# A change to a kernel

A Trainium2 kernel in raw Bass. Each change is traced through the code before it is run; then its result is given, and at the end why.

## The inputs

The reference program's inputs, by name, type and shape:

~~~text
x: float32 [4, 256, 256]
ctx_2048: float32 [4, 256, 256]
itok_BxS_13_99985: int32 [4, 256]
L0_attn_Wq: float32 [256, 256]
L0_attn_Wk: float32 [256, 256]
L0_attn_Wv: float32 [256, 256]
L0_attn_Wo: float32 [256, 256]
L0_xattn_gamma: float32 []
L0_ffn_w_up: float32 [512, 256]
L0_ffn_w_down: float32 [256, 512]
L1_attn_Wq: float32 [256, 32, 64]
L1_attn_bq: float32 [32, 64]
L1_attn_Wk: float32 [256, 8, 64]
L1_attn_bk: float32 [8, 64]
L1_attn_Wv: float32 [256, 8, 64]
L1_attn_bv: float32 [8, 64]
L1_attn_Wo: float32 [32, 64, 256]
L1_attn_bo: float32 [256]
L1_attn_sinks: float32 [32]
L1_ffn_gate_w: float32 [32, 256]
L1_ffn_Wg: float32 [32, 256, 96]
L1_ffn_Wu: float32 [32, 256, 96]
L1_ffn_Wd: float32 [32, 96, 256]
L1_ffn_cWg: float32 [16, 256, 128]
L1_ffn_cWu: float32 [16, 256, 128]
L1_ffn_cWd: float32 [16, 128, 256]
~~~

## The kernel

This version passes the check below. Parts that the changes do not touch are left out, as marked.

~~~python
import numpy as np
import concourse.bass as bass
from concourse import mybir
from contextlib import ExitStack
F32 = mybir.dt.float32
F32R = mybir.dt.float32r
BF16 = mybir.dt.bfloat16
U32 = mybir.dt.uint32
ALU = mybir.AluOpType
ACT = mybir.ActivationFunctionType
AX = mybir.AxisListType
B, S, D = 4, 256, 256
P = 128
NT = B * S // P
KD = D // P
# ... lines 16 to 20 left out
NE, INTER = 32, 96
NC, CINTER = 16, 128
TOPK = 4
# ... lines 24 to 27 left out
def need(eng, sem, value):
    if not (isinstance(value, int) and value <= 0):
        eng.wait_ge(sem, value)
# ... lines 31 to 34 left out
        self.eng, self.sem, self.n = eng, sem, 0
    def link(self, ins):
        self.n += 1
        ins.then_inc(self.sem, 1)
        self.eng.wait_ge(self.sem, self.n)
# ... lines 40 to 42 left out
    def sb(self, name, shape, dt=F32):
        return self.stack.enter_context(self.nc.sbuf_tensor(name, shape, dt))
    def ps(self, name, shape, dt=F32):
        return self.stack.enter_context(self.nc.psum_tensor(name, shape, dt))
    spent = []
    def sem(self, name):
        sem = self.nc.alloc_semaphore(name)
        if self.passing:
            Store.spent.append(sem)
        return sem
# ... lines 53 to 60 left out
def attention(nc, consts, name, units, stage_q, stage_k, stage_v, out_of, *, width, pairs, mask=None, causal=False,
              scale=1.0, sinks_of=None):
    NB = units // 2
    with ExitStack() as stack:
        st = Store(nc, stack)
# ... lines 66 to 92 left out
        normed = st.sem(name + "_normed")
        turned = st.sem(name + "_turned")
# ... lines 95 to 100 left out
        ident = consts["ident"]
        block = stack.enter_context(nc.Block())
# ... lines 103 to 119 left out
        def _(pool):
            pool.memset(Vs[:], 0.0).then_inc(cleared, 1)
            for w in range(2):
                stage_k(pool, KM[:, w], w, w, 0).then_inc(staged_k, 1)
            def norm(k, u):
                pool.wait_ge(recip, k + 1)
                p = Pr[:, u % 4, :, 0:keys(u)]
                pool.tensor_tensor(p, p, rd[:, u % 4, :].unsqueeze(2).to_broadcast([P, 4, keys(u)]),
                                   ALU.mult).then_inc(normed, 1)
            def rounds(I, last_round):
                for u in range(4):
                    k = 4 * I + u
                    if u % 2 == 1 and not last_round:
                        pool.wait_ge(scored, k + 1)
                        hold(pool, passed_p)
                        stage_k(pool, KM[:, u // 2], 2 * I + 2 + u // 2, u // 2,
                                I + 1).then_inc(staged_k, 1)
                    norm(k, u)
            rounds(0, False)
            with pool.Fori(1, NB - 1) as I:
                rounds(I, False)
            rounds(NB - 1, True)
        @block.tensor
        def _(pe):
            def body(k, u, I):
# ... lines 145 to 156 left out
                if lags(k, u, I, 3) and (current(I) or u < 3):
                    v = (u - 3) % 4
                    pe.wait_ge(normed, k - 2)
# ... lines 160 to 165 left out
                    last.then_inc(turned, 1)
# ... lines 167 to 186 left out
        def _(act):
            def body(k, u, I):
                if lags(k, u, I, 3) and (current(I) or u < 3):
                    v = (u - 3) % 4
                    act.wait_ge(turned, k - 2)
                    need(act, mixed, k - 4)
                    n = keys(v) // P
                    nc.scalar.activation(PT[:, v % 2, 0:2, 0:n, :], psT[:, 0:2, 0:n, :],
                                         ACT.Copy).then_inc(copied_a, 1)
# ... lines 196 to 201 left out
                if current(I):
# ... lines 203 to 205 left out
                    for h in range(4):
                        src = Sm[:, u % 2, h, 0:n] if mask is not None else psS[:, u % 2, h, 0:n]
                        last = nc.scalar.activation(Pr[:, u, h, 0:n], src, ACT.Exp,
                                                    bias=nm[:, u, h:h + 1], scale=scale,
# ... lines 210 to 215 left out
        def _(dve):
            for w in range(2):
                stage_q(Qs[:, w], w, w, 0).then_inc(staged_q, 1)
            def body(k, u, I):
# ... lines 220 to 234 left out
                if before:
                    dve.wait_ge(expd, k)
                    if sinks_of is not None:
                        nc.vector.tensor_tensor(den[:, v, :], den[:, v, :], es[:, v, :],
                                                ALU.add).then_inc(summed, 1)
# ... lines 240 to 253 left out
                if current(I) and sinks_of is not None:
                    dve.wait_ge(maxed, 2 * k + 2)
                    nc.vector.tensor_tensor(sk[:, u, :], nm[:, u, :], sinks, ALU.add).then_inc(shifted, 1)
                if lags(k, u, I, 3) and (current(I) or u < 3):
                    v = (u - 3) % 4
                    dve.wait_ge(turned, k - 2)
# ... lines 260 to 272 left out
class Norm:
    def __init__(self, nc, consts, st, name):
# ... lines 275 to 284 left out
        self.normed = st.sem(name + "_normed")
    def begin(self, dve):
        self.chain = Chain(dve, self.chain_sem)
    def stat(self, t, last=None):
# ... lines 289 to 299 left out
    def root(self, act):
        act.wait_ge(self.has_var, 1)
        self.nc.scalar.activation(self.std[:, :], self.mv[:, :, 1], ACT.Sqrt,
                                  bias=self.eps[:, 0:1]).then_inc(self.has_std, 1)
    def apply(self, dve, out):
        dve.wait_ge(self.has_std, 1)
        self.chain.link(self.nc.vector.reciprocal(self.rstd[:, :], self.std[:, :]))
        for t in range(NT):
            self.nc.vector.tensor_scalar(out[:, t, :], self.R[:, t, :], self.mv[:, t, 0:1],
                                         self.rstd[:, t:t + 1], ALU.subtract,
                                         ALU.mult).then_inc(self.normed, 1)
def staggered(stages):
    for time in range(NT + len(stages) - 1):
        for s in reversed(range(len(stages))):
            if 0 <= time - s < NT and stages[s] is not None:
                stages[s](time - s)
# ... lines 316 to 319 left out
        self.scale = st.sb("w_scale", [P, 2])
def project_0(nc, c, XT, W0, QT, KT, V, WU, WD, ternary, loads):
    with ExitStack() as stack:
        st = Store(nc, stack)
        ps = st.ps("p0_ps", [P, 8, 512])
# ... lines 325 to 337 left out
        block = stack.enter_context(nc.Block())
        jobs = [(a, half, n) for a in range(2) for half in range(KD) for n in range(2)]
        @block.tensor
        def _(pe):
            for i, (a, half, n) in enumerate(jobs):
                pe.wait_ge(loads["w0" + "qk"[a]], 16)
                pe.wait_ge(loads["xT%d" % n], 16)
# ... lines 345 to 361 left out
            nc.tensor.matmul(ps[:, 0, 0:2], c["ones"], wabs[:, :], start=True, stop=True).then_inc(w_mean, 1)
# ... lines 363 to 393 left out
        def _(pool):
            for i, (a, half, n) in enumerate(jobs):
                pool.wait_ge(rot, 2 * (i + 1))
                out = (QT, KT)[a].rearrange("p (b h) s -> p b h s", h=KD)[:, 2 * n:2 * n + 2, half, :]
                pool.tensor_tensor(out, T1[:, i % 2, :].rearrange("p (b s) -> p b s", b=2),
                                   T2[:, i % 2, :].rearrange("p (b s) -> p b s", b=2),
                                   ALU.add).then_inc(roped, 1)
        @block.scalar
        def _(act):
            for t in range(NT):
                act.wait_ge(v_made, t + 1)
                out = V.rearrange("p (b g) k c -> p b g k c", g=4)[:, t // 2, :, t % 2, :]
                nc.scalar.activation(out, ps[:, 4 + t % 4, 0:D].rearrange("p (g c) -> p g c", g=4),
                                     ACT.Copy).then_inc(v_kept, 1)
def output_norm(nc, c, name, X, product, tiles_in=None):
    with ExitStack() as stack:
        st = Store(nc, stack)
        ps = st.ps(name + "_ps", [P, 4, 512])
        ln = Norm(nc, c, st, name)
        made = st.sem(name + "_made")
        taken = st.sem(name + "_taken")
        block = stack.enter_context(nc.Block())
        @block.tensor
        def _(pe):
            for t in range(NT):
                need(pe, taken, t - 3)
                product(pe, ps[:, t % 4, 0:D], t).then_inc(made, 1)
        @block.vector
        def _(dve):
            ln.begin(dve)
            for t in range(NT):
                dve.wait_ge(made, t + 1)
                nc.vector.tensor_tensor(ln.R[:, t, :], ps[:, t % 4, 0:D], X[:, t, :],
                                        ALU.add).then_inc(taken, 1)
                dve.wait_ge(taken, t + 1)
                ln.stat(t)
            ln.apply(dve, X)
        @block.scalar
        def _(act):
            ln.root(act)
def cross_norm(nc, c, X, Y, gamma):
    with ExitStack() as stack:
        st = Store(nc, stack)
        ln = Norm(nc, c, st, "lx")
        block = stack.enter_context(nc.Block())
        @block.vector
        def _(dve):
            ln.begin(dve)
            for t in range(NT):
                last = nc.vector.scalar_tensor_tensor(
                    out=ln.R[:, t, :], in0=Y[:, t, :], scalar=gamma[:, 0:1], in1=X[:, t, :],
                    op0=ALU.mult, op1=ALU.add)
            ln.chain.link(last)
            ln.stats_of(range(NT))
            ln.apply(dve, X)
        @block.scalar
        def _(act):
            ln.root(act)
def feed_forward_0(nc, c, X, HAD, ternary, loads):
    with ExitStack() as stack:
        st = Store(nc, stack)
        TU, TD, wsc = ternary.TU, ternary.TD, ternary.scale
        xt = st.sb("ff_xt", [P, KD, P])
# ... lines 457 to 471 left out
        sc = st.sb("ff_sc", [P, 2, NT])
        dq = st.sb("ff_dq", [P, 2, NT])
        psX = st.ps("ff_psX", [P, 512])
# ... lines 475 to 481 left out
        ln = Norm(nc, c, st, "ff")
# ... lines 483 to 485 left out
        ident, identb = c["ident"], c["identb"]
# ... lines 487 to 493 left out
        block = stack.enter_context(nc.Block())
        @block.tensor
        def _(pe):
            pe.wait_ge(loads["had"], 16)
            def x_turn(t):
# ... lines 499 to 502 left out
                last.then_inc(s["xT"], 1)
            def rotate(t):
                pe.wait_ge(s["xt"], t + 1)
# ... lines 506 to 544 left out
            def down(t):
# ... lines 546 to 550 left out
                last.then_inc(s["down"], 1)
# ... lines 552 to 554 left out
        def _(act):
            def keep_xt(t):
                act.wait_ge(s["xT"], t + 1)
                need(act, s["rot"], t)
                nc.scalar.activation(xt[:, :, :], psX[:, 0:D].rearrange("p (k t) -> p k t", k=KD),
                                     ACT.Copy).then_inc(s["xt"], 1)
            def round1(t):
                act.wait_ge(s["q1"], t + 1)
                need(act, s["q1T"], t)
                nc.scalar.activation(q1b[:, :], q1[:, :], ACT.Copy, bias=-MAGIC).then_inc(s["q1b"], 1)
            def keep_q1(t):
                act.wait_ge(s["q1T"], t + 1)
                need(act, s["up"], t)
                nc.scalar.activation(q1T[:, :, :], psQ[:, 0:D].rearrange("p (k t) -> p k t", k=KD),
                                     ACT.Copy).then_inc(s["q1Tc"], 1)
            def relu(t):
                act.wait_ge(s["up"], t + 1)
                nc.scalar.activation(hr[:, :], psU[:, :], ACT.Relu,
                                     scale=dq[:, 0, t:t + 1]).then_inc(s["hr"], 1)
# ... lines 574 to 576 left out
            def keep_h(t):
                act.wait_ge(s["hT"], t + 1)
                need(act, s["rot2"], t)
                nc.scalar.activation(hT[:, :, :], psH[:, :, :], ACT.Copy).then_inc(s["hTc"], 1)
            def keep_rot2(t):
                act.wait_ge(s["rot2"], t + 1)
                need(act, s["mixed"], t - 1)
                nc.scalar.activation(z[:, t % 2], psR2.rearrange("p (b n) -> p b n", b=4),
                                     ACT.Copy).then_inc(s["rot2c"], 1)
            def round2(t):
                act.wait_ge(s["q2"], t + 1)
                need(act, s["q2T"], t)
                nc.scalar.activation(q2b[:, :], q2[:, :], ACT.Copy, bias=-MAGIC).then_inc(s["q2b"], 1)
            def keep_q2(t):
                act.wait_ge(s["q2T"], t + 1)
                need(act, s["down"], t)
                nc.scalar.activation(q2T[:, :, :], psQ2[:, 0:I0].rearrange("p (k t) -> p k t", k=4),
                                     ACT.Copy).then_inc(s["q2Tc"], 1)
# ... lines 595 to 598 left out
        def _(pool):
            link = Chain(pool, s["pool"]).link
            def mix(t):
                pool.wait_ge(s["rot2c"], t + 1)
                need(pool, s["mixed"], t)
                r = t % 2
                pool.tensor_tensor(half[:, 0::2, :], z[:, r, 0::2, :], z[:, r, 1::2, :], ALU.add)
                link(pool.tensor_tensor(half[:, 1::2, :], z[:, r, 0::2, :], z[:, r, 1::2, :], ALU.subtract))
                need(pool, s["q2"], t - 1)
                pool.tensor_tensor(full[:, r, 0:2, :], half[:, 0:2, :], half[:, 2:4, :], ALU.add)
                pool.tensor_tensor(full[:, r, 2:4, :], half[:, 0:2, :], half[:, 2:4, :],
                                   ALU.subtract).then_inc(s["mixed"], 1)
            for t in range(NT):
                mix(t)
        @block.vector
        def _(dve):
            ln.begin(dve)
            link = ln.chain.link
            def quantise(jobs):
# ... lines 618 to 633 left out
                each(lambda i, t, src, out, norm, done: nc.vector.tensor_scalar(
                    out, out, -127.0, MAGIC, ALU.max, ALU.add).then_inc(s[done], 1))
# ... lines 636 to 647 left out
            def take(t):
                dve.wait_ge(s["down"], t + 1)
                nc.vector.scalar_tensor_tensor(out=ln.R[:, t, :], in0=psY[:, 0:D],
                                               scalar=dq[:, 1, t:t + 1], in1=X[:, t, :],
                                               op0=ALU.mult, op1=ALU.add).then_inc(s["taken"], 1)
                dve.wait_ge(s["taken"], t + 1)
# ... lines 654 to 659 left out
def project_1(nc, c, X, W1, BIAS, QT, KT, V, loads):
    CH = (NQ1 + 2 * NKV1) // 512
    with ExitStack() as stack:
        st = Store(nc, stack)
        xt = st.sb("p1_xt", [P, 2, KD, P])
# ... lines 665 to 668 left out
        ps = st.ps("p1_ps", [P, 2, 512])
        psX = st.ps("p1_psX", [P, 512])
        psT = st.ps("p1_psT", [P, 2, 2, 512])
        xT = st.sem("p1_xT")
# ... lines 673 to 678 left out
        turned = st.sem("p1_turned")
        kept = st.sem("p1_kept")
        block = stack.enter_context(nc.Block())
# ... lines 682 to 686 left out
        def _(pe):
            pe.wait_ge(loads["w1"], 16)
            def turn_x(t):
# ... lines 690 to 693 left out
                last.then_inc(xT, 1)
            def turn(r):
                t, ch = rotary[r]
                pe.wait_ge(roped, r + 1)
                need(pe, kept, r - 1)
                for j in range(4 if ch < 4 else 8):
                    last = nc.tensor.transpose(psT[:, r % 2, j // 4, (j % 4) * P:(j % 4 + 1) * P],
                                               qr[:, r % 2, j * P:(j + 1) * P], c["ident"][:, :])
                last.then_inc(turned, 1)
# ... lines 703 to 722 left out
        def _(act):
            def keep_x(t):
                act.wait_ge(xT, t + 1)
                need(act, made, (t - 1) * CH)
                nc.scalar.activation(xt[:, t % 2, :, :], psX[:, 0:D].rearrange("p (k t) -> p k t", k=KD),
                                     ACT.Copy).then_inc(xk, 1)
            keep_x(0)
            for r, (t, ch) in enumerate(rotary):
                if ch == 2 and t + 1 < NT:
                    keep_x(t + 1)
                act.wait_ge(turned, r + 1)
                at = slice((t % 2) * P, (t % 2 + 1) * P)
# ... lines 735 to 746 left out
        def _(dve):
            def sum_up(r):
# ... lines 749 to 751 left out
                need(dve, turned, r - 1)
                if ch < 4:
                    nc.vector.tensor_tensor(qr[:, r % 2, 0:512], T1[:, r % 2, :], T2[:, r % 2, :],
                                            ALU.add).then_inc(roped, 1)
                else:
                    dup = qr[:, r % 2, :].rearrange("p (v a d) -> p v a d", v=HKV, a=2)
                    for a in range(2):
                        last = nc.vector.tensor_tensor(
                            dup[:, :, a, :], T1[:, r % 2, :].rearrange("p (v d) -> p v d", v=HKV),
                            T2[:, r % 2, :].rearrange("p (v d) -> p v d", v=HKV), ALU.add)
                    last.then_inc(roped, 1)
            dve.wait_ge(loads["bias1"], 16)
            for i, (t, ch) in enumerate(chunks):
                dve.wait_ge(made, i + 1)
                if ch == CH - 1:
                    out = V.rearrange("p (v b) k d -> p v b k d", b=B)[:, :, t // 2, t % 2, :]
                    nc.vector.tensor_tensor(out, ps[:, i % 2, :].rearrange("p (v d) -> p v d", v=HKV),
                                            BIAS[:, ch * 512:(ch + 1) * 512].rearrange("p (v d) -> p v d", v=HKV),
                                            ALU.add).then_inc(biased, 1)
# ... lines 771 to 773 left out
                nc.vector.tensor_tensor(qs[:, r % 2, :], ps[:, i % 2, :], BIAS[:, ch * 512:(ch + 1) * 512],
                                        ALU.add).then_inc(biased, 1)
# ... lines 776 to 788 left out
        def _(pool):
            for i, (t, ch) in enumerate(chunks):
                if (t, ch) not in seq:
                    continue
                r = seq[(t, ch)]
                pool.wait_ge(biased, i + 1)
                need(pool, roped, r - 1)
                pool.tensor_tensor(T1[:, r % 2, :].rearrange("p (h d) -> p h d", h=8),
# ... lines 797 to 803 stand in the diff
        tf = st.sb("te_tf", [P, NT])
        ge = st.sb("te_ge", [P, E + 1, NT])
        own = st.sb("te_own", [P, E, NT])
        xt = st.sb("te_xt", [P, KD, P])
        h = st.sb("te_h", [P, D])
        sg = st.sb("te_sg", [P, D])
        a = st.sb("te_a", [P, D])
        aT = st.sb("te_aT", [P, KD, P])
        psX = st.ps("te_psX", [P, 512])
# ... lines 813 to 821 stand in the diff
            def x_turn(t):
                need(pe, s["xt"], t)
                for k in range(KD):
                    last = nc.tensor.transpose(psX[:, k * P:(k + 1) * P],
                                               X[:, t, k * P:(k + 1) * P], c["ident"][:, :])
                last.then_inc(s["xT"], 1)
            def by_experts(ps, left):
                for j in range(E // 2):
                    for k in range(KD):
                        last = nc.tensor.matmul(ps[:, 2 * j:2 * j + 2, :], left[:, k, :],
                                                CT[:, 2 * j:2 * j + 2, k, :],
                                                start=(k == 0), stop=(k == KD - 1))
                return last
            def up(t):
                pe.wait_ge(s["xt"], t + 1)
                need(pe, s["picked"], t)
                by_experts(psH, xt).then_inc(s["h"], 1)
            def a_turn(t):
                pe.wait_ge(s["a"], t + 1)
                need(pe, s["at"], t)
                for k in range(KD):
                    last = nc.tensor.transpose(psA[:, k * P:(k + 1) * P], a[:, k * P:(k + 1) * P],
                                               c["ident"][:, :])
                last.then_inc(s["aT"], 1)
            def down(t):
                pe.wait_ge(s["at"], t + 1)
# ... lines 848 to 853 stand in the diff
                act.wait_ge(s["xT"], t + 1)
                need(act, s["h"], t)
                nc.scalar.activation(xt[:, :, :], psX[:, 0:D].rearrange("p (k t) -> p k t", k=KD),
                                     ACT.Copy).then_inc(s["xt"], 1)
            def silu(t):
                act.wait_ge(s["picked"], t + 1)
                need(act, s["a"], t)
                nc.scalar.activation(sg[:, :], h[:, :], ACT.Silu).then_inc(s["sg"], 1)
            def keep_a(t):
                act.wait_ge(s["aT"], t + 1)
                need(act, s["down"], t)
                nc.scalar.activation(aT[:, :, :], psA[:, 0:D].rearrange("p (k t) -> p k t", k=KD),
# ... lines 866 to 871 stand in the diff
            link = ln.chain.link
            dve.wait_ge(loads["tok"], 16)
            link(nc.vector.tensor_copy(tf[:, :], TOK[:, :]))
            link(nc.vector.memset(ge[:, 0, :], 1.0))
            link(nc.vector.memset(ge[:, E, :], 0.0))
            for e in range(1, E):
                link(nc.vector.tensor_scalar(ge[:, e, :], tf[:, :], 3125.0 * e, None, ALU.is_ge))
            link(nc.vector.tensor_tensor(own[:, :, :], ge[:, 0:E, :], ge[:, 1:E + 1, :], ALU.subtract))
            def own_of(out, ps, t, start, done):
                for e in range(E):
                    if e == 0 and start is None:
                        last = nc.vector.tensor_scalar(out, ps[:, e, :], own[:, e, t:t + 1], None, ALU.mult)
                    else:
                        last = nc.vector.scalar_tensor_tensor(out=out, in0=ps[:, e, :], scalar=own[:, e, t:t + 1],
                                                              in1=start if e == 0 else out,
                                                              op0=ALU.mult, op1=ALU.add)
# ... lines 888 to 891 left out
            def gated(t):
                dve.wait_ge(s["h"], t + 1)
                own_of(h[:, :], psH, t, None, s["picked"])
                dve.wait_ge(s["sg"], t + 1)
                need(dve, s["aT"], t)
                nc.vector.tensor_tensor(a[:, :], h[:, :], sg[:, :], ALU.mult).then_inc(s["a"], 1)
            def take(t):
                dve.wait_ge(s["down"], t + 1)
                own_of(ln.R[:, t, :], psY, t, X[:, t, :], s["taken"])
# ... lines 901 to 918 stand in the diff
        ones = st.sb("ro_ones", [P, P], BF16)
        full = st.sb("ro_full", [P, NE])
        ends = st.sb("ro_ends", [P, 2, NE + NE // 2])
        first = st.sb("ro_first", [P, NE])
        slot = st.sb("ro_slot", [P, NT, NE])
        pos = st.sb("ro_pos", [P, PAIRS])
        tile = st.sb("ro_tile", [P, PAIRS])
        place = st.sb("ro_place", [P, PAIRS])
        in_tile = st.sb("ro_in_tile", [P, PAIRS, NTILE], F32R)
        in_place = st.sb("ro_in_place", [P, PAIRS, P], F32R)
        number = st.sb("ro_number", [P, NTILE])
# ... lines 930 to 965 stand in the diff
                nc.tensor.matmul(psN[:, 0:NE], ones[:, :], chosen[:, t, :], start=(t == 0), stop=(t == NT - 1))
            nc.tensor.matmul(psR[:, 0:NT * NE], before[:, :], chosen.rearrange("p t e -> p (t e)"),
                             start=True, stop=False)
            for t in range(NT - 1):
                later = NT - 1 - t
                last = nc.tensor.matmul(psR[:, (t + 1) * NE:NT * NE], ones[:, :],
                                        chosen[:, t, :].unsqueeze(1).to_broadcast([P, later, NE]),
                                        start=False, stop=(t == NT - 2))
            last.then_inc(s["ranked"], 1)
            pe.wait_ge(s["owned"], 1)
            for n in range(2):
                last = nc.tensor.matmul(psN[0:1, (n + 1) * P:(n + 1) * P + NTILE], owner[:, n:n + 1],
                                        c["ident"][0:NTILE, 0:NTILE], start=True, stop=True)
            last.then_inc(s["rowed"], 1)
            for i in range(PAIRS):
                if i % NT == 0:
                    pe.wait_ge(s["numbered"], i // NT + 1)
                    pe.wait_ge(s["placed"], i // NT + 1)
                last = nc.tensor.matmul(psP[:, 0:NTILE], in_place[:, i, :], in_tile[:, i, :],
                                        start=(i == 0), stop=(i == PAIRS - 1))
# ... lines 986 to 1006 stand in the diff
                which = slice(k * NT, (k + 1) * NT)
                pool.wait_ge(s["located"], k + 1)
                pool.tensor_tensor(in_tile[:, which, :], in_tile[:, which, :].bitcast(F32),
                                   c["pairs"][:, which].unsqueeze(2).to_broadcast([P, NT, NTILE]),
                                   ALU.mult).then_inc(s["numbered"], 1)
        @block.vector
        def _(dve):
            link = Chain(dve, s["dve"]).link
            nc.vector.memset(tiles.owner[:, :], 0)
# ... lines 1016 to 1022 stand in the diff
                last = nc.vector.max(top[:, t, :], sc[:, t, :])
            link(last)
            for t in range(NT):
                last = nc.vector.max_index(idx[:, t, :], top[:, t, :], sc[:, t, :])
            link(last)
            link(nc.vector.tensor_copy(idf[:, :, :], idx[:, :, :]))
            link(nc.vector.tensor_tensor(
# ... lines 1030 to 1039 stand in the diff
            link(nc.vector.tensor_scalar(full[:, :], full[:, :], MAGIC, MAGIC, ALU.add, ALU.subtract))
            pad = NE // 2
            link(nc.vector.tensor_copy(ends[:, 0, pad:], full[:, :]))
            a, step = 0, 1
            while step < NE:
                link(nc.vector.tensor_tensor(ends[:, 1 - a, pad:], ends[:, a, pad:],
                                             ends[:, a, pad - step:pad + NE - step], ALU.add))
                a, step = 1 - a, 2 * step
# ... lines 1048 to 1050 left out
            link(nc.vector.tensor_tensor(slot[:, :, :], psR[:, 0:NT * NE].rearrange("p (t e) -> p t e", t=NT),
                                         first[:, :].unsqueeze(1).to_broadcast([P, NT, NE]), ALU.add))
            link(nc.vector.tensor_tensor(picked[:, :, :, :], sel[:, :, :, :],
                                         slot[:, :, :].unsqueeze(1).to_broadcast([P, TOPK, NT, NE]), ALU.mult))
            link(nc.vector.tensor_reduce(pos[:, :], picked.rearrange("p k t e -> p (k t) e"), AX.X, ALU.add))
            link(nc.vector.tensor_scalar(over[:, :], end[0:NTILE, :], c["pairs"][0:NTILE, 0:1], None, ALU.is_lt))
            nc.vector.tensor_reduce(owner[:, 1:2], over.rearrange("p (c g) -> p c g", g=2)[:, :, 1], AX.X, ALU.add)
            nc.vector.tensor_reduce(owner[:, 0:1], over[:, :], AX.X, ALU.add).then_inc(s["owned"], 1)
            link(nc.vector.tensor_scalar(tile[:, :], pos[:, :], 1.0 / P, -(P - 1) / (2.0 * P), ALU.mult, ALU.add))
            link(nc.vector.tensor_scalar(tile[:, :], tile[:, :], MAGIC, MAGIC, ALU.add, ALU.subtract))
            link(nc.vector.scalar_tensor_tensor(out=place[:, :], in0=tile[:, :], scalar=-float(P), in1=pos[:, :],
                                                op0=ALU.mult, op1=ALU.add))
            for k in range(TOPK):
                which = slice(k * NT, (k + 1) * NT)
                for out, width, of, done in ((in_tile, NTILE, tile, "located"), (in_place, P, place, "placed")):
# ... lines 1066 to 1069 left out
            dve.wait_ge(s["rowed"], 1)
            nc.vector.tensor_scalar(tiles.owner[:, 4:4 + NTILE], psN[0:1, P:P + NTILE], NE - 1.0, None, ALU.min)
            nc.vector.tensor_scalar(tiles.chunk[:, 4:4 + NTILE], psN[0:1, 2 * P:2 * P + NTILE], NC - 1.0, None,
                                    ALU.min)
            dve.wait_ge(s["ordered"], 1)
            link(nc.vector.tensor_scalar(empty[:, :], psP[:, 0:NTILE], 0.0, c["past"][:, 0:1],
                                         ALU.is_equal, ALU.mult))
            link(nc.vector.scalar_tensor_tensor(out=number[:, :], in0=psP[:, 0:NTILE], scalar=-1.0,
                                                in1=empty[:, :], op0=ALU.add, op1=ALU.add))
            target = tiles.index[:, LAG:LAG + NTILE, 1]
            link(nc.vector.tensor_copy(target, number[:, :]))
            nc.vector.tensor_scalar(tiles.index[:, 0:NTILE, 0], target, NT * P - 1, None, ALU.bitwise_and)
class Weights:
    def __init__(self, st):
        self.w_in = st.sb("w_in", [P, NE * KD, 2 * INTER])
        self.c_in = st.sb("c_in", [P, NC * KD, 2 * CINTER])
        self.w_out = st.sb("w_out", [P, NE, D])
        self.c_out = st.sb("c_out", [P, NC, D])
LAG = 6
class Tiles:
    def __init__(self, st):
# ... lines 1091 to 1096 stand in the diff
        self.total = st.sb("ti_total", [P, NT])
def experts(nc, c, tiles, W, rows, pairs, loads):
    NB = NTILE // 4
    with ExitStack() as stack:
        st = Store(nc, stack)
        xg = st.sb("ex_xg", [P, 4, D])
        xt = st.sb("ex_xt", [P, 2, KD, P])
        sg = st.sb("ex_sg", [P, 2, INTER + CINTER])
        a = st.sb("ex_a", [P, 2, 2, P])
        aT = st.sb("ex_aT", [P, 2, 2, P])
        y = st.sb("ex_y", [P, 4, D])
        index = st.sb("ex_index", [P, 4, 2], U32)
        picked = st.sb("ex_picked", [P, TOPK, NT, NE])
        psX = st.ps("ex_psX", [P, 2, 512])
        psG = st.ps("ex_psG", [P, 2, 512])
        psA = st.ps("ex_psA", [P, 2, 512])
# ... lines 1113 to 1121 left out
        block = stack.enter_context(nc.Block())
# ... lines 1123 to 1136 left out
        def _(pool):
# ... lines 1138 to 1140 left out
            def aim(n, K, J):
# ... lines 1142 to 1145 left out
                pool.tensor_copy(index[:, 2 * n:2 * n + 2, :],
                                 tiles.index[:, bass.ds(K + 2 * n, 2), :]).then_inc(s["aimed"], 1)
# ... lines 1148 to 1240 left out
        def _(act):
            def body(k, u, I):
                now = lagging(k, u, I, 0)
                if now:
                    act.wait_ge(s["xturned"], k + 1)
                    need(act, s["hidden"], k - 1)
                    nc.scalar.activation(xt[:, u % 2], psX[:, u % 2, 0:D].rearrange("p (k t) -> p k t", k=KD),
                                         ACT.Copy).then_inc(s["xcopied"], 1)
# ... lines 1249 to 1257 left out
                if three:
# ... lines 1259 to 1261 left out
                    nc.scalar.activation(y[:, v, :], psD[:, v % 2, 0:D], ACT.Copy).then_inc(s["ycopied"], 1)
# ... lines 1263 to 1294 left out
def combine(nc, c, X, tiles, pairs, out):
    with ExitStack() as stack:
        st = Store(nc, stack)
        ln = Norm(nc, c, st, "co")
# ... lines 1299 to 1308 left out
        block = stack.enter_context(nc.Block())
        @block.sync
        def _(sp):
            for t in range(0, NT):
                sp.dma_start(G[:, t], view[t]).then_inc(came[t], 16)
            for n in range(2):
                sp.wait_ge(ln.normed, 4 * n + 4)
                sp.dma_start(out[4 * n:4 * n + 4].rearrange("t p d -> p t d"),
                             Z[:, 4 * n:4 * n + 4, :]).then_inc(written, 16)
            sp.wait_ge(written, 32)
        @block.scalar
        def _(act):
            for t in by_pool:
                act.wait_ge(came[t], 16)
                for k in range(TOPK):
                    last = nc.scalar.activation(G[:, t, k, :], G[:, t, k, :], ACT.Copy,
                                                scale=tiles.weight[:, k, t:t + 1])
                last.then_inc(scaled, 1)
            ln.root(act)
        @block.gpsimd
        def _(pool):
            link = Chain(pool, order).link
            for n, t in enumerate(by_pool):
                pool.wait_ge(scaled, n + 1)
                for k in range(TOPK):
                    last = pool.tensor_tensor(ln.R[:, t, :], X[:, t, :] if k == 0 else ln.R[:, t, :],
                                              G[:, t, k, :], ALU.add)
                    if k < TOPK - 1:
                        link(last)
                last.then_inc(summed, 1)
        @block.vector
        def _(dve):
            ln.begin(dve)
            for group in by_vector:
                for t in group:
                    dve.wait_ge(came[t], 16)
                for k in range(TOPK):
                    for t in group:
                        last = nc.vector.scalar_tensor_tensor(
                            out=ln.R[:, t, :], in0=G[:, t, k, :], scalar=tiles.weight[:, k, t:t + 1],
                            in1=X[:, t, :] if k == 0 else ln.R[:, t, :], op0=ALU.mult, op1=ALU.add)
                    ln.chain.link(last)
                for t in group:
                    ln.stat(t, last=False)
            for n, t in enumerate(by_pool):
                dve.wait_ge(summed, n + 1)
                ln.stat(t, last=(n == len(by_pool) - 1))
            ln.apply(dve, Z)
TABLE = dict(ident=P, ones=P, hm=8, hx=4, pm=2, slots=P, before=P, pairs=TOPK * NT, past=1, cos0=S, sin0=S, causal=2 * S, window=2 * S,
             cos1=2 * D1, sin1=2 * D1, eps=1)
def decoder(nc, x, xT, ctx, ctxT, tok, w0, wo0, gamma, wu, wd, had, w1, bias1, wo1, bo1, sinks, gate,
            w_in, w_out, c_in, c_out, table, out):
    stack = ExitStack()
    with stack:
        Store.spent.clear()
        top = Store(nc, stack, passing=False)
        X = top.sb("X", [P, NT, D])
        TB = top.sb("table", [P, sum(TABLE.values())])
        identb = top.sb("identb", [P, P], BF16)
        CT = top.sb("CT", [P, B, KD, D])
        TOK = top.sb("TOK", [P, NT], mybir.dt.int32)
        GM = top.sb("GM", [P, 1])
        loads = {n: top.sem("load_" + n) for n in (
            "x", "xT0", "xT1", "w0q", "w0k", "w0v", "consts", "ctx", "ctxT", "tok", "gamma", "wo0", "wff", "had", "w1",
            "bias1", "wo1", "sinks", "bo1", "gate", "w_in", "c_in", "w_out", "c_out")}
        rows = nc.dram_tensor("rows", (NT * P, D), F32, kind="Internal").ap()
        pairs = nc.dram_tensor("pairs", (TOPK * NT * P, D), F32, kind="Internal").ap()
        c, at = {}, 0
# ... lines 1377 to 1391 left out
        with ExitStack() as layer0:
# ... lines 1393 to 1399 left out
            with ExitStack() as attn0:
                a0 = Store(nc, attn0)
                XT = a0.sb("XT", [P, KD, B * S])
# ... lines 1403 to 1407 left out
                with nc.Block() as block:
                    @block.sync
                    def _(sp):
                        xTs = xT.rearrange("(k p) s -> p k s", p=P)
                        for n in range(2):
                            sp.dma_start(XT[:, :, n * 512:(n + 1) * 512],
                                         xTs[:, :, n * 512:(n + 1) * 512]).then_inc(loads["xT%d" % n], 16)
                        sp.dma_start(TB[:], table).then_inc(loads["consts"], 16)
                        sp.dma_start(X[:], x.rearrange("t p d -> p t d")).then_inc(loads["x"], 16)
                        sp.dma_start(WO0[:], wo0.rearrange("g p o -> p g o")).then_inc(loads["wo0"], 16)
                        sp.dma_start(WU[:], wu.rearrange("(k p) o -> p k o", p=P)).then_inc(loads["wff"], 16)
                        sp.dma_start(WD[:], wd.rearrange("(k p) o -> p k o", p=P)).then_inc(loads["wff"], 16)
                        sp.dma_start(HAD[:], had.rearrange("(k p) o -> p k o", p=P)).then_inc(loads["had"], 16)
                    @block.scalar
                    def _(act):
                        for n, m in (("q", slice(0, 2)), ("k", slice(2, 4)), ("v", slice(4, 5))):
                            act.dma_start(W0[:, m], w0[m].rearrange("m (k p) o -> p m k o", p=P)
                                          ).then_inc(loads["w0" + n], 16)
                        act.dma_start(CTX[:], ctx.rearrange("t p d -> p t d")).then_inc(loads["ctx"], 16)
                        act.dma_start(CT[:], ctxT.rearrange("b (k p) s -> p (b k) s", p=P)).then_inc(loads["ctxT"], 16)
                        act.dma_start(TOK[:], tok).then_inc(loads["tok"], 16)
                        act.dma_start(GM[:], gamma.to_broadcast([P, 1])).then_inc(loads["gamma"], 16)
                        act.dma_start(W1[:], w1.rearrange("(k p) o -> p k o", p=P)).then_inc(loads["w1"], 16)
                        act.dma_start(SK[:], sinks.to_broadcast([P, H1])).then_inc(loads["sinks"], 16)
                        act.dma_start(BO1[:], bo1.to_broadcast([P, D])).then_inc(loads["bo1"], 16)
# ... lines 1433 to 1453 left out
                    def _(dve):
                        dve.wait_ge(loads["x"], 16)
                        nc.vector.tensor_copy(identb[:], c["ident"])
                output_norm(nc, c, "o0", X, product0)
            with ExitStack() as attnx:
# ... lines 1459 to 1470 left out
                attention(nc, c, "ax", 8, stage_qx, stage_kx, stage_vx,
                          lambda w, half: Y[:, w, half * P:(half + 1) * P], width=32, pairs=False,
                          scale=INV_SQRT32)
                with nc.Block() as block:
                    @block.vector
                    def _(dve):
                        dve.wait_ge(loads["gamma"], 16)
# ... lines 1478 to 1480 left out
        with ExitStack() as layer1:
# ... lines 1482 to 1486 left out
            with ExitStack() as proj1:
                BIAS = Store(nc, proj1).sb("BIAS", [P, NQ1 + 2 * NKV1])
                with nc.Block() as block:
                    @block.sync
                    def _(sp):
                        sp.dma_start(BIAS[:], bias1.to_broadcast([P, NQ1 + 2 * NKV1])).then_inc(loads["bias1"], 16)
                project_1(nc, c, X, W1, BIAS, QT1, KT1, V1, loads)
            with nc.Block() as block:
                @block.sync
                def _(sp):
                    sp.dma_start(WO1, wo1.rearrange("(v p) o -> p v o", p=P)).then_inc(loads["wo1"], 16)
                @block.vector
                def _(dve):
                    dve.wait_ge(loads["sinks"], 16)
                    nc.vector.tensor_scalar(NSK[:], SK[:], -1.0, None, ALU.mult)
# ... lines 1502 to 1505 left out
            def stage_v1(Vs, w, r, I):
                return nc.scalar.activation(Vs, V1[:, w, :, :], ACT.Copy)
            def sinks_of(w, r, I):
                at = bass.ds((I // 2) * 4, 4)
                return SK[:, at], NSK[:, at]
# ... lines 1511 to 1513 left out
            with nc.Block() as block:
                @block.vector
                def _(dve):
                    dve.wait_ge(loads["bo1"], 16)
                    for t in range(NT):
                        nc.vector.tensor_tensor(X[:, t, :], X[:, t, :], BO1[:], ALU.add)
# ... lines 1520 to 1529 left out
        tiles = Tiles(top)
        with ExitStack() as moe:
            m = Store(nc, moe)
            W = Weights(m)
            GW = m.sb("GW", [P, KD, NE])
            with nc.Block() as block:
                @block.sync
                def _(sp):
                    sp.dma_start(GW[:], gate.rearrange("(k p) e -> p k e", p=P)).then_inc(loads["gate"], 16)
                    sp.dma_start(W.w_in[:], w_in).then_inc(loads["w_in"], 16)
# ... lines 1540 to 1547 stand in the diff
INV_SQRT32 = float(np.float32(1.0) / np.sqrt(np.float32(32.0)))
def constants():
    f = np.float32
    part = np.arange(P)
    inv0 = f(1.0) / f(10000.0) ** (np.arange(0, DK0, 2, dtype=f) / f(DK0))
    ang0 = np.outer(np.arange(S, dtype=f), inv0).astype(f)
    row = (part % DK0) // 2
    sign = np.where(part % 2 == 0, -1.0, 1.0).astype(f)[:, None]
# ... lines 1556 to 1562 left out
    values = dict(
        ident=np.eye(P), ones=np.ones((P, P)), hm=part[:, None] // DK0 == np.arange(8),
# ... lines 1565 to 1575 left out
def arrays_of(inputs):
# ... lines 1577 to 1585 left out
    return dict(
        x=x.reshape(NT, P, D), xT=x.reshape(B * S, D).T, ctx=ctx.reshape(NT, P, D),
# ... lines 1588 to 1612 left out
~~~

## The check

Each version is built for the chip and then run in the instruction-level simulator with its race detector on. The run must end, and the outputs must be finite and agree with the reference within bounds. A version can fail by a data race, a semaphore race, a deadlock, NaN or inf, wrong values, a read of memory that it has not written, or a refusal by the build. The simulator fills memory that was never written with NaN and refuses most reads of bytes that still belong to an earlier tile.

## Change 1, to the kernel above

~~~diff
--- before.py
+++ after.py
@@ -797,7 +797,7 @@
                                    qs[:, r % 2, :].rearrange("p (h d) -> p h d", h=8),
                                    c["cos1"][:, t % 2, :].unsqueeze(1).to_broadcast([P, 8, D1]),
                                    ALU.mult).then_inc(cosd, 1)
-def token_experts(nc, c, X, CT, TOK, loads):
+def token_experts(nc, c, X, CT, TOK, GW, tiles, loads, rows):
     with ExitStack() as stack:
         st = Store(nc, stack)
         E = B
@@ -813,9 +813,20 @@
         psH = st.ps("te_psH", [P, E, D])
         psA = st.ps("te_psA", [P, 512])
         psY = st.ps("te_psY", [P, E, D])
+        psL = st.ps("te_psL", [P, 512])
+        turned = (psX, psA)
+        zT = st.sb("te_zT", [P, 2, KD, P])
+        warm = st.sb("te_warm", [P, 1])
         ln = Norm(nc, c, st, "te")
-        s = {n: st.sem("te_" + n) for n in ("xT", "xt", "h", "picked", "sg", "a", "aT", "at", "down", "taken")}
+        s = {n: st.sem("te_" + n) for n in ("xT", "xt", "h", "picked", "sg", "a", "aT", "at", "down", "taken",
+                                           "zT", "zt", "logits")}
+        in_rows = st.sem("te_in_rows")
         block = stack.enter_context(nc.Block())
+        @block.sync
+        def _(sp):
+            sp.wait_ge(ln.normed, NT)
+            sp.dma_start(rows.rearrange("(t p) d -> p t d", p=P), X[:]).then_inc(in_rows, 16)
+            sp.wait_ge(in_rows, 16)
         @block.tensor
         def _(pe):
             pe.wait_ge(loads["ctxT"], 16)
@@ -848,6 +859,22 @@
                 need(pe, s["taken"], t)
                 by_experts(psY, aT).then_inc(s["down"], 1)
             staggered([x_turn, up, a_turn, down])
+            def z_turn(t):
+                pe.wait_ge(ln.normed, t + 1)
+                need(pe, s["zt"], t - 1)
+                for k in range(KD):
+                    last = nc.tensor.transpose(turned[t % 2][:, k * P:(k + 1) * P],
+                                               X[:, t, k * P:(k + 1) * P], c["ident"][:, :])
+                last.then_inc(s["zT"], 1)
+            def logit(t):
+                pe.wait_ge(s["zt"], t + 1)
+                if t == 0:
+                    pe.wait_ge(loads["gate"], 16)
+                for k in range(KD):
+                    last = nc.tensor.matmul(psL[:, t * NE:(t + 1) * NE], zT[:, t % 2, k, :], GW[:, k, :],
+                                            start=(k == 0), stop=(k == KD - 1))
+                last.then_inc(s["logits"], 1)
+            staggered([z_turn, None, logit])
         @block.scalar
         def _(act):
             def keep_xt(t):
@@ -866,6 +893,15 @@
                                      ACT.Copy).then_inc(s["at"], 1)
             staggered([keep_xt, silu, keep_a])
             ln.root(act)
+            nc.scalar.activation(warm[:, :], c["ones"][:, 0:1], ACT.Exp)
+            for t in range(NT):
+                act.wait_ge(s["zT"], t + 1)
+                need(act, s["logits"], t - 1)
+                nc.scalar.activation(zT[:, t % 2], turned[t % 2][:, 0:D].rearrange("p (k t) -> p k t", k=KD),
+                                     ACT.Copy).then_inc(s["zt"], 1)
+            act.wait_ge(s["logits"], NT)
+            nc.scalar.activation(tiles.sc[:, :, :], psL[:, 0:NT * NE].rearrange("p (t e) -> p t e", t=NT),
+                                 ACT.Exp, scale=-1.0)
         @block.vector
         def _(dve):
             ln.begin(dve)
@@ -901,18 +937,18 @@
                 ln.stat(t)
             staggered([None, gated, None, take])
             ln.apply(dve, X)
-def route(nc, c, X, GW, tiles, loads, rows):
+            dve.wait_ge(s["logits"], NT)
+            nc.vector.tensor_copy(tiles.lg[:, :, :], psL[:, 0:NT * NE].rearrange("p (t e) -> p t e", t=NT))
+def route(nc, c, tiles):
     with ExitStack() as stack:
         st = Store(nc, stack)
         PAIRS = TOPK * NT
-        XT = st.sb("ro_XT", [P, 2, KD, P])
-        lg = st.sb("ro_lg", [P, NT, NE])
         nmx = st.sb("ro_nmx", [P, NT])
-        sc = st.sb("ro_sc", [P, NT, NE])
+        picks = st.sb("ro_picks", [P, NT, NE])
         top = st.sb("ro_top", [P, NT, 8])
         idx = st.sb("ro_idx", [P, NT, 8], U32)
         idf = st.sb("ro_idf", [P, NT, 8])
-        ex, sel = tiles.ex, tiles.sel
+        lg, sc, ex, sel = tiles.lg, tiles.sc, tiles.ex, tiles.sel
         picked = st.sb("ro_picked", [P, TOPK, NT, NE])
         chosen = st.sb("ro_chosen", [P, NT, NE], BF16)
         before = st.sb("ro_before", [P, P], BF16)
@@ -930,36 +966,15 @@
         empty = st.sb("ro_empty", [P, NTILE])
         over = st.sb("ro_over", [NTILE, NE])
         owner = st.sb("ro_owner", [NTILE, 2])
-        psX = st.ps("ro_psX", [P, 2, 512])
-        psL = st.ps("ro_psL", [P, 512])
         psR = st.ps("ro_psR", [P, 512])
         psN = st.ps("ro_psN", [P, 512])
         psP = st.ps("ro_psP", [P, 512])
         s = {n: st.sem("ro_" + n) for n in (
-            "xT", "xt", "logits", "shift", "exped", "dve", "bf16", "chosen", "ranked", "located",
-            "numbered", "owned", "rowed", "placed", "ordered", "rows")}
+            "shift", "dve", "bf16", "chosen", "ranked", "located", "numbered", "owned", "rowed", "placed",
+            "ordered")}
         block = stack.enter_context(nc.Block())
-        @block.sync
-        def _(sp):
-            sp.dma_start(rows.rearrange("(t p) d -> p t d", p=P), X[:]).then_inc(s["rows"], 16)
-            sp.wait_ge(s["rows"], 16)
         @block.tensor
         def _(pe):
-            def turn(t):
-                need(pe, s["xt"], t - 1)
-                for k in range(KD):
-                    last = nc.tensor.transpose(psX[:, t % 2, k * P:(k + 1) * P],
-                                               X[:, t, k * P:(k + 1) * P], c["ident"][:, :])
-                last.then_inc(s["xT"], 1)
-            def logit(t):
-                pe.wait_ge(s["xt"], t + 1)
-                if t == 0:
-                    pe.wait_ge(loads["gate"], 16)
-                for k in range(KD):
-                    last = nc.tensor.matmul(psL[:, t * NE:(t + 1) * NE], XT[:, t % 2, k, :], GW[:, k, :],
-                                            start=(k == 0), stop=(k == KD - 1))
-                last.then_inc(s["logits"], 1)
-            staggered([turn, None, logit])
             pe.wait_ge(s["bf16"], 1)
             pe.wait_ge(s["chosen"], 1)
             for t in range(NT):
@@ -986,21 +1001,11 @@
             last.then_inc(s["ordered"], 1)
         @block.scalar
         def _(act):
-            nc.scalar.activation(nmx[:, :], c["ones"][:, 0:NT], ACT.Exp)
             nc.scalar.activation(before[:, :], c["before"], ACT.Copy)
             nc.scalar.activation(ones[:, :], c["ones"], ACT.Copy).then_inc(s["bf16"], 1)
-            for t in range(NT):
-                act.wait_ge(s["xT"], t + 1)
-                need(act, s["logits"], t - 1)
-                nc.scalar.activation(XT[:, t % 2], psX[:, t % 2, 0:D].rearrange("p (k t) -> p k t", k=KD),
-                                     ACT.Copy).then_inc(s["xt"], 1)
-            act.wait_ge(s["logits"], NT)
-            nc.scalar.activation(sc[:, :, :], psL[:, 0:NT * NE].rearrange("p (t e) -> p t e", t=NT),
-                                 ACT.Exp, scale=-1.0).then_inc(s["exped"], 1)
             act.wait_ge(s["shift"], 1)
             for t in range(NT):
-                last = nc.scalar.activation(ex[:, t, :], lg[:, t, :], ACT.Exp, bias=nmx[:, t:t + 1])
-            last.then_inc(s["exped"], 1)
+                nc.scalar.activation(ex[:, t, :], lg[:, t, :], ACT.Exp, bias=nmx[:, t:t + 1])
         @block.gpsimd
         def _(pool):
             for k in range(TOPK):
@@ -1016,7 +1021,6 @@
             nc.vector.memset(tiles.chunk[:, :], 0)
             nc.vector.memset(tiles.index[:, :, :], 0)
             link(nc.vector.memset(ends[:, :, :], 0.0))
-            dve.wait_ge(s["exped"], 1)
             link(nc.vector.tensor_scalar(sc[:, :, :], sc[:, :, :], 1.0, None, ALU.add))
             link(nc.vector.reciprocal(sc[:, :, :], sc[:, :, :]))
             for t in range(NT):
@@ -1030,10 +1034,8 @@
                 sel[:, :, :, :], c["slots"][:, 0:NE].unsqueeze(1).unsqueeze(1).to_broadcast([P, TOPK, NT, NE]),
                 idf[:, :, 0:TOPK].rearrange("p t k -> p k t").unsqueeze(3).to_broadcast([P, TOPK, NT, NE]),
                 ALU.is_equal))
-            link(nc.vector.tensor_reduce(lg[:, :, :], sel.rearrange("p k t e -> p t e k"), AX.X, ALU.add))
-            nc.vector.tensor_copy(chosen[:, :, :], lg[:, :, :]).then_inc(s["chosen"], 1)
-            dve.wait_ge(s["chosen"], 1)
-            link(nc.vector.tensor_copy(lg[:, :, :], psL[:, 0:NT * NE].rearrange("p (t e) -> p t e", t=NT)))
+            link(nc.vector.tensor_reduce(picks[:, :, :], sel.rearrange("p k t e -> p t e k"), AX.X, ALU.add))
+            nc.vector.tensor_copy(chosen[:, :, :], picks[:, :, :]).then_inc(s["chosen"], 1)
             nc.vector.tensor_reduce(nmx[:, :], lg[:, :, :], AX.X, ALU.max, negate=True).then_inc(s["shift"], 1)
             dve.wait_ge(s["ranked"], 1)
             link(nc.vector.tensor_scalar(full[:, :], psN[:, 0:NE], 1.0 / P, (P - 1) / (2.0 * P), ALU.mult, ALU.add))
@@ -1091,6 +1093,8 @@
         self.owner = st.sb("ti_owner", [1, NTILE + 8], mybir.dt.int32)
         self.chunk = st.sb("ti_chunk", [1, NTILE + 8], mybir.dt.int32)
         self.index = st.sb("ti_index", [P, NTILE + 8, 2], U32)
+        self.lg = st.sb("ti_lg", [P, NT, NE])
+        self.sc = st.sb("ti_sc", [P, NT, NE])
         self.ex = st.sb("ti_ex", [P, NT, NE])
         self.sel = st.sb("ti_sel", [P, TOPK, NT, NE])
         self.weight = st.sb("ti_weight", [P, TOPK, NT])
@@ -1540,8 +1544,8 @@
                     sp.dma_start(W.c_in[:], c_in).then_inc(loads["c_in"], 16)
                     sp.dma_start(W.w_out[0:INTER], w_out).then_inc(loads["w_out"], 16)
                     sp.dma_start(W.c_out[:], c_out).then_inc(loads["c_out"], 16)
-            token_experts(nc, c, X, CT, TOK, loads)
-            route(nc, c, X, GW, tiles, loads, rows)
+            token_experts(nc, c, X, CT, TOK, GW, tiles, loads, rows)
+            route(nc, c, tiles)
             experts(nc, c, tiles, W, rows, pairs, loads)
         combine(nc, c, X, tiles, pairs, out)
 RSQRT512 = float(np.float32(1.0) / np.sqrt(np.float32(512.0)))
~~~

### Trace

1. Hunks in order.
- `token_experts` gains `GW, tiles, loads, rows`.
- New there: bank `psL`, the pair `turned = (psX, psA)`, `zT`, `warm`, semaphores `zT`, `zt`, `logits`, `in_rows`, and a sync block that stores X to `rows`.
- PE gains `z_turn` and `logit`. ACT gains the `warm` Exp, eight copies into `zT` and an Exp of `psL` into `tiles.sc`. DVE gains a copy of `psL` into `tiles.lg`.
- `route` loses X, GW, loads, rows, its sync block, `XT`, `psX`, `psL`, the logits and the `exped`, `xT`, `xt`, `logits` and `rows` semaphores. It gains `picks` and takes `lg`, `sc` from tiles.
- `Tiles` gains `lg` and `sc`. The two calls change.

2. Space. In `token_experts`, `psX` is 1 bank, `psH` [P, 4, 256] fp32 is 4096 bytes or 2 banks, `psA` 1, `psY` 2 and `psL` 1, which makes 7 of 8. SBUF grows by 1024 bytes each for `lg` and `sc` (8*32*4) for the rest of the kernel, and by 2048 for `zT` plus 4 for `warm` locally. `route` gives up 2048 + 1024 + 1024 and takes `picks` at 1024. The growth is small, and a complete total cannot be formed from the printed lines.

3. Does `z_turn` overwrite `psX` or `psA` while ACT still reads them? `z_turn(0)` writes `psX`, whose last reader is `keep_xt(7)`. `up(7)` earlier on PE did `pe.wait_ge(s["xt"], 8)`. `z_turn(1)` writes `psA`, whose last reader `keep_a(7)` raises `at` to 8, and `down(7)` waited for `at` >= 8. Both old readers are finished. `z_turn(2)` returns to `psX` with `need(pe, s["zt"], 1)`, the copy of tile 0; `z_turn(7)` needs `zt` >= 6, the copy of tile 5 out of `psA`. The banks rotate safely.

4. `zT` has two slots. ACT trip t = 2 needs `logits` >= 1, so `logit(0)` has read slot 0; t = 7 needs 6, so `logit(5)` has read slot 1. `logit(t)` waits for `zt` >= t + 1. PE order is z0, z1, logit0, z2, logit1, z3, and so on to logit6, logit7. For z2, `zt` >= 1 requires only z0. For ACT t = 2, `logits` >= 1 comes from logit0, ahead of z2 on PE. No cycle appears here.

5. Who supplies X? `ln.apply(dve, X)` writes each tile and increments `normed` on the instruction, and `z_turn(t)` waits for t + 1. The count starts after `has_std`, which ACT raises in `ln.root(act)`, ahead of its new loop, so ACT does not stand in front of its own supplier. The store to `rows` waits for 8, when all tiles are written; X is not written again in this block, and `sp.wait_ge(in_rows, 16)` holds the block until the data lands.

6. Accumulation in `psL`: eight groups, columns 32t to 32t + 31, each with `start` on k = 0 and `stop` on k = 1, on PE in sequence. A later `start` clears status bits over the bank but leaves finished data alone, as the Trainium skill says under PSUM. Group t is complete before group t + 1 opens, so the values stand. `zT` and `GW` are both fp32, and `logit(0)` waits for `loads["gate"]` 16.

7. `warm` reads `c["ones"]`, a loaded constant, and nobody reads `warm`. It shares no bytes with the ACT instructions around it. SBUF operands on ACT are legal.

8. The end of the phase. ACT: `act.wait_ge(s["logits"], NT)` and then an Exp whose input is `psL[:, 0:NT * NE]`. DVE: `dve.wait_ge(s["logits"], NT)` and then a `tensor_copy` whose input is `psL[:, 0:NT * NE]`. Is there an order between these two?
ACT reaches its wait after copying tile 7 into `zT`, before `logit(7)` can run. DVE reaches its wait after issuing the last `apply` tile, which `z_turn(7)` needed. So both are normally parked when the count goes from 7 to 8, and both are released by the same increment. The ACT Exp increments nothing, and the DVE copy waits for nothing else.

9. Are two reads harmless? In SBUF they would be. `psL` is one 2 KiB bank, and both instructions cover all 128 partitions, thus all four quadrants. The PSUM page of the Trainium skill counts ACT and DVE reads together on one bank and quadrant as a collision, reads against reads included; the hardware does not arbitrate, raises an error, and mostly returns wrong data. Each instruction streams 256 elements per partition, hundreds of nanoseconds, so the two overlap.

10. Did the old code keep them apart? ACT's Exp of `psL` ended with `.then_inc(s["exped"], 1)`. DVE did `dve.wait_ge(s["exped"], 1)` before it touched `sc`, and copied `psL` to `lg` much later. That wait ordered the two reads. The diff removes the increment, the wait and the semaphore, and nothing takes their place for `psL`. The two reads of one bank are unordered.

11. The remaining places in `route`. `sc` and `lg` are written at the end of the previous block and read here without a wait. Block ends order such handoffs elsewhere: `identb` is written by DVE with no increment and used in later blocks. The removed `exped` increments leave no printed waiter; lines 1048 to 1050 and 1066 to 1069 are left out.

12. `picks` replaces `lg` as the count buffer. The reduce is linked before the copy to `chosen`, whose increment PE waits for. The removed `dve.wait_ge(s["chosen"], 1)` guarded the overwrite of `lg`, which no longer happens. `nmx` is written by the DVE reduce of `lg` and read by ACT after `shift`. The old ACT write of `nmx` is gone too, so no conflict stays there. `ex` reads `lg`, which nothing overwrites. Those values stay right.

13. Correction to the weight of step 9: a detector that looks only for pairs with a write would miss two reads, and values would then come out right. The check's list, however, names a PSUM bank conflict among the races, and this pair has no ordering and meets on every likely schedule.

14. Weighing: deadlock, space, stale data and wrong values closed on the printed lines. The single open fault is the ACT Exp and the DVE copy reading the `psL` bank under the same `logits` wait. The forecast is a report of a PSUM bank conflict between them at the end of `token_experts`; the remaining doubt is whether a pair of reads is reported.

Verdict before the run: it fails with a data race (chance of passing: 27 in 100).

### Result

The version failed with a data race.

~~~text
PsumBankConflict: PSUM bank conflict (core 0): Activation READ(te_psL) and the earlier DVE READ(te_psL) both use PSUM bank 6, partitions 0-31, and nothing orders them: the earlier instruction is DVE instruction #1977 and engine Activation is only synchronized with DVE instructions through #1976.
Prior Instruction I-6350 : DVE TensorCopy wait:S[te_logits]>=8 out=[dt.float32@ti_lg_set:[[256, 128], [1, 256]]] in=[dt.float32@te_psL_set:[[512, 128], [1, 256]]] 
Current Instruction I-6129 : ACT Activation wait:S[te_logits]>=8 out=[dt.float32@ti_sc_set:[[256, 128], [1, 256]]] in=[dt.float32@te_psL_set:[[512, 128], [1, 256]], 0, -1, 0] func=ActivationFunctionType.Exp 
~~~

## Trying a fix

Steps 8 to 10 found this: the `te_psL` conflict on bank 6, partitions 0-31, is DVE I-6350 against ACT I-6129, both released by `te_logits` >= 8. Activation is synchronized only through DVE #1976, not #1977. A completion increment must order the two reads; restoring `exped` does so.

~~~diff
--- before.py
+++ after.py
@@ -820,5 +820,5 @@
         ln = Norm(nc, c, st, "te")
         s = {n: st.sem("te_" + n) for n in ("xT", "xt", "h", "picked", "sg", "a", "aT", "at", "down", "taken",
-                                           "zT", "zt", "logits")}
+                                           "zT", "zt", "logits", "exped")}
         in_rows = st.sem("te_in_rows")
         block = stack.enter_context(nc.Block())
@@ -902,5 +902,5 @@
             act.wait_ge(s["logits"], NT)
             nc.scalar.activation(tiles.sc[:, :, :], psL[:, 0:NT * NE].rearrange("p (t e) -> p t e", t=NT),
-                                 ACT.Exp, scale=-1.0)
+                                 ACT.Exp, scale=-1.0).then_inc(s["exped"], 1)
         @block.vector
         def _(dve):
@@ -938,5 +938,5 @@
             staggered([None, gated, None, take])
             ln.apply(dve, X)
-            dve.wait_ge(s["logits"], NT)
+            dve.wait_ge(s["exped"], 1)
             nc.vector.tensor_copy(tiles.lg[:, :, :], psL[:, 0:NT * NE].rearrange("p (t e) -> p t e", t=NT))
 def route(nc, c, tiles):
~~~

The Exp increments `exped` on completion, so the DVE copy starts after that read; the Exp's own wait for `logits` >= 8 also places the copy after the last matmul. ACT needs nothing from DVE after `apply`, so no cycle arises. One semaphore is added and no memory. The remaining risk is a second fault hidden in the handoff of `sc` and `lg` to `route`, or in left-out lines; passing is likely. Chance of passing: 89 in 100.

The patched version passed the check.

The pass confirms that ordering the Exp before the DVE copy closes the conflict; the patched version was not run on a chip. The patch cures the fault and gives up only the overlap of the two reads, which was the fault itself. "A completion increment must order the two reads" is too strong: both reads issued from one engine would need no increment. The three edits passed together; no run tested one alone.

## Why change 1 failed

The rule is on the PSUM page of the Trainium skill: two engines on one bank and quadrant collide, reads against reads included. In the passing kernel the Exp ended in `.then_inc(s["exped"], 1)`, and DVE did `dve.wait_ge(s["exped"], 1)` long before its `psL` copy. A chip would be harmed when the reads overlap: the page measured ScalarE and VectorE reads raising `PSUM_COLLISION` and mostly returning wrong data.

The trace in hindsight. Steps 8 to 10 decided it. Two steps have a false detail that does not touch the cause. Step 1 says that `token_experts` gains `loads`; it had that parameter already, and gains `GW`, `tiles` and `rows`. Step 13 says that the check's list names a PSUM bank conflict; the list names a data race, and the conflict was reported under that heading. Step 13 allowed that with a writes-only detector "values would then come out right"; that concerned the check, and on a chip step 9 already gives wrong data. The result settles the doubt of step 14, whether a pair of reads is reported: it is. Step 11 rested partly on lines left out, and on `identb` for the order at block ends; the patched version, which keeps `sc` and `lg` handed over that way, passed. Step 2 formed no full space total; the program was built and reached the simulator.

To carry over. When a change moves a PSUM evacuation and drops a semaphore, check whether two engines now read the same bank behind the same count; in PSUM two unordered reads of one bank and quadrant by different engines are a conflict.
